# A change to a kernel

A Trainium2 kernel in raw Bass. Each change is traced through the code before it is run; then its result is given, and at the end why.

## The inputs

The reference program's inputs, by name, type and shape:

~~~text
x: float32 [32, 64, 128]
ctx_1024: float32 [32, 1601, 128]
mask_BxS2_bk0: bool [32, 1601]
L0_xattn_ln_x_g: float32 [128]
L0_xattn_ln_x_b: float32 [128]
L0_xattn_ln_l_g: float32 [128]
L0_xattn_ln_l_b: float32 [128]
L0_xattn_Wq: float32 [128, 1024]
L0_xattn_Wkv: float32 [128, 2048]
L0_xattn_Wout: float32 [1024, 128]
L0_xattn_ln_o_g: float32 [128]
L0_xattn_ln_o_b: float32 [128]
L0_attn_Wq: float32 [128, 128]
L0_attn_bq: float32 [128]
L0_attn_Wk: float32 [128, 128]
L0_attn_bk: float32 [128]
L0_attn_Wv: float32 [128, 128]
L0_attn_bv: float32 [128]
L0_attn_Wo: float32 [128, 128]
L0_attn_bo: float32 [128]
L0_attn_slopes: float32 [16]
L0_ffn_clip_x: float32 [1]
L0_ffn_clip_down: float32 [1]
L0_ffn_w_gate: float32 [352, 128]
L0_ffn_w_up: float32 [352, 128]
L0_ffn_w_down: float32 [128, 352]
~~~

## The kernel

This version passes the check below. Parts that the changes do not touch are left out, as marked.

~~~python
from contextlib import ExitStack
import numpy as np
import concourse.bass as bass
from concourse import mybir
F32 = mybir.dt.float32
F16 = mybir.dt.float16
BF16 = mybir.dt.bfloat16
U8 = mybir.dt.uint8
I32 = mybir.dt.int32
ALU = mybir.AluOpType
ACT = mybir.ActivationFunctionType
AX = mybir.AxisListType
B, M, N, D, H, E = 32, 64, 1601, 128, 16, 64
HQ = H * M
PAIRS = B // 2
P = 128
HALF = HQ // 2
LAG = 2
RING = 4
SRING = 2
EPS = 1e-5
AH, AE = 16, 8
FF = 352
FC = [(0, 128), (128, 128), (256, 96)]
TOK = B * M
# ... lines 26 to 29 left out
class Plan:
    def __init__(self, first, at):
        self.FIRST, self.KEYS = first, N - first
        self.FULL = self.KEYS // P
# ... lines 34 to 40 stand in the diff
        self.JOB_MAX = self.JOB_THI + self.GROUPS
        self.JOB_TLO = self.JOB_MAX + 8 * self.PARTS
        self.JOB_MT = self.JOB_TLO + self.GROUPS
# ... lines 44 to 51 stand in the diff
        return [j for j, step in enumerate(self.at["Q"]) if step == t]
    def max_jobs(self, t):
        j0 = self.JOB_MAX + sum(u for w, u in self.at["MAX"].items() if w < t)
        return range(j0, j0 + self.at["MAX"].get(t, 0))
WHOLE = Plan(0, dict(
    STATS={0: (0, 5), 1: (5, 9), 2: (9, 13)}, AGGR=3, RSTD=4, XHAT=6, MASK=7,
    XLO={8: (0, 3), 9: (3, 6), 10: (6, 9), 11: (9, 11), 12: (11, 13)}, ONES=13,
# ... lines 59 to 73 stand in the diff
    with es:
        sb = lambda name, shape, dt: es.enter_context(nc.sbuf_tensor(name, shape, dt))
        def happened(value):
            return not isinstance(value, int) or value > 0
        s_a_hi = es.enter_context(nc.semaphore("a_hi"))
        s_amax_ready = es.enter_context(nc.semaphore("amax_ready"))
        s_consts = es.enter_context(nc.semaphore("consts"))
# ... lines 81 to 107 left out
        s_ident = es.enter_context(nc.semaphore("ident"))
# ... lines 109 to 111 left out
        s_in_lat = es.enter_context(nc.semaphore("in_lat"))
# ... lines 113 to 121 left out
        s_jobs_made = es.enter_context(nc.semaphore("jobs_made"))
        s_jobs_taken = es.enter_context(nc.semaphore("jobs_taken"))
        s_kexp_ready = es.enter_context(nc.semaphore("kexp_ready"))
        s_lat_loaded = es.enter_context(nc.semaphore("lat_loaded"))
        s_lat_moments = es.enter_context(nc.semaphore("lat_moments"))
        s_lat_rstd = es.enter_context(nc.semaphore("lat_rstd"))
        s_lat_stored = es.enter_context(nc.semaphore("lat_stored"))
        s_lat_ve = es.enter_context(nc.semaphore("lat_ve"))
        s_lhat_ready = es.enter_context(nc.semaphore("lhat_ready"))
        s_lnT_ready = es.enter_context(nc.semaphore("lnT_ready"))
        s_lt_ready = es.enter_context(nc.semaphore("lt_ready"))
        s_mask32_ready = es.enter_context(nc.semaphore("mask32_ready"))
# ... lines 134 to 155 left out
        s_scores_ready = es.enter_context(nc.semaphore("scores_ready"))
# ... lines 157 to 161 left out
        s_setup_dve = es.enter_context(nc.semaphore("setup_dve"))
        s_setup_made = es.enter_context(nc.semaphore("setup_made"))
# ... lines 164 to 167 left out
        s_smax_ready = es.enter_context(nc.semaphore("smax_ready"))
# ... lines 169 to 171 left out
        s_tsc_shifted = es.enter_context(nc.semaphore("tsc_shifted"))
        s_uc_copied = es.enter_context(nc.semaphore("uc_copied"))
        s_ul_copied = es.enter_context(nc.semaphore("ul_copied"))
        s_un_ready = es.enter_context(nc.semaphore("un_ready"))
        s_up_made = es.enter_context(nc.semaphore("up_made"))
        s_values_done = es.enter_context(nc.semaphore("values_done"))
# ... lines 178 to 192 left out
        s_ctx_loaded = [es.enter_context(nc.semaphore(f"ctx_loaded{k}")) for k in range(2)]
        lnT_dram = nc.dram_tensor("lnT_dram", [2, D, TOK], F16).ap()
        ltT_dram = nc.dram_tensor("ltT_dram", [2, D, TOK], F16).ap()
        lt_dram = nc.dram_tensor("lt_dram", [TOK, 2, D], F16).ap()
        den_dram = nc.dram_tensor("den_dram", [2, HQ], F32).ap()
        raw = sb("raw", [P, 2, WHOLE.CH, D], F32)
        xt_h = sb("xt_h", [P, 2, WHOLE.CH, D], F16)
        xt_l = sb("xt_l", [P, 2, WHOLE.CH, D], F16)
        xtT_h = sb("xtT_h", [P, 2, WHOLE.CH * P], F16)
        xtT_l = sb("xtT_l", [P, 2, WHOLE.CH * P], F16)
        qkc_h = sb("qkc_h", [P, 2, HQ], F16)
        qkc_l = sb("qkc_l", [P, 2, HQ], F16)
        qkl_h = sb("qkl_h", [P, HQ], F16)
        qkl_l = sb("qkl_l", [P, HQ], F16)
        mrow = sb("mrow", [1, HQ], F16)
        mT = sb("mT", [8, P], F16)
        mx = sb("mx", [P, 8, 4], F32)
        negm = sb("negm", [P, 8], F32)
        maskbias = sb("maskbias", [P, 2, WHOLE.CH], F32)
        p32 = sb("p32", [P, RING, HALF], F32)
        p_h = sb("p_h", [P, RING, HALF], F16)
# ... lines 214 to 220 stand in the diff
        rstd = sb("rstd", [P, WHOLE.CH], F32)
        a_h = sb("a_h", [P, 2, H, D], F16)
        a_l = sb("a_l", [P, 2, H, D], F16)
        b_w = sb("b_w", [P, 2, H, D], F32)
# ... lines 225 to 240 left out
        wvF = [words(6144, 8, D), words(7168, 8, D)]
        fold_map = words(8192, 4, D)
        wout_sb = words(10240, 8, D)
        lat = words(11264, PAIRS, D)
# ... lines 245 to 251 stand in the diff
        fwd = words(11520, FF)
        diag = words(11872, D)
        lnT_all = x2_all[:, :, :].rearrange("p a b -> p (a b)").bitcast(F16).rearrange("p (a b) -> p a b", a=2)
        ltT_all = xf_all[:, :, :].rearrange("p a b -> p (a b)").bitcast(F16).rearrange("p (a b) -> p a b", a=2)
# ... lines 256 to 258 left out
        un = words(6144, 2, H, 2 * M)
        kexp = words(10240, 2, AH, M)
        tsc = words(12288, AH, M)
# ... lines 262 to 273 left out
        onesrow = sb("onesrow", [1, WHOLE.CH * P], F16)
# ... lines 275 to 278 left out
        rows = {k: sb(f"row_{k}", [P, D], F32) for k in ("go", "bo", "abo", "abv")}
# ... lines 280 to 288 left out
        early = sb("early", [P, 2], F32)
# ... lines 290 to 315 left out
        sst = sb("sst", [P, PAIRS, 6], F32)
        smv = sb("smv", [P, PAIRS, 2], F32)
        sve = sb("sve", [P, PAIRS], F32)
        srs = sb("srs", [P, PAIRS], F32)
        smax = sb("smax", [P, AH], F32)
        sden = sb("sden", [P, 8, 2], F32)
        cx = sb("cx", [P, D], F32)
# ... lines 323 to 330 stand in the diff
        def setup_done(kind, k):
            q = SETUP.index((kind, k))
            who = LAST[kind]
            return {"act": s_setup_act, "dve": s_setup_dve}[who], sum(LAST[j] == who for j, _ in SETUP[:q + 1])
        def setup_bank(kind, k):
            return bank[SETUP.index((kind, k)) % 8]
        def setup_made(kind, k):
            return SETUP.index((kind, k)) + 1
        def head_of(hg, c):
            return 2 * (4 * (hg // 2) + c) + hg % 2
        def heads_of(t, k):
            cl, hg = divmod(k, 4)
            return t[:, cl, 8 * (hg // 2) + hg % 2:8 * (hg // 2) + 8:2, :]
        by_head = lambda bk: bk[:, :].rearrange("p (h d) -> p h d", h=4)
# ... lines 345 to 353 left out
        def slot_of(plan, k, t):
            return (k * plan.STEPS + t) % RING
# ... lines 356 to 359 left out
        def drain_pairs(plan, tail):
# ... lines 361 to 366 left out
        block = es.enter_context(nc.Block())
        @block.sync
        def _(sp):
# ... lines 370 to 382 stand in the diff
                sp.wait_ge(s_jobs_taken, n * plan.JOBS + plan.JOBS)
                sp.dma_start(mrow[0:1, :], mT[:, :]).then_inc(s_shift_loaded, 16)
                sp.dma_start(qkc_h[127:128, par, :], mT[:, :]).then_inc(s_shift_loaded, 16)
            def den_rows(b, par):
                sp.wait_ge(s_ul_copied, 2 * b + 2)
                sp.wait_ge(s_uc_copied, 2 * b + 2)
# ... lines 389 to 482 left out
        def _(pool):
# ... lines 484 to 492 left out
            g.affine_select(out=ident[:, :], in_=ident[:, :], pattern=[[-1, P]], compare_op=ALU.not_equal,
                            fill=1.0, base=0, channel_multiplier=1).then_inc(s_ident, 1)
# ... lines 495 to 503 left out
            g.memset(onesrow[:, :], 1.0)
            g.memset(xt_l[:, :, :, 127:128], 0.0)
            g.memset(vblk[:, :, :, :], 0.0).then_inc(s_pool_c, 1)
# ... lines 507 to 514 stand in the diff
                pool.wait_ge(s_lat_ve, r + 1)
                g.tensor_tensor(srs[:, :], sve[:, :], nhalf[:, :], ALU.pow).then_inc(s_lat_rstd, 1)
            masked, count = setup_done("mask", WHOLE)
            pool.wait_ge(masked, count)
            def prep(plan, n, par, t):
                at, CH = plan.at, plan.CH
                if t == at["RSTD"]:
                    pool.wait_ge(s_ctx_moments, n + 1)
                    g.tensor_tensor(ve[:, 0:CH], mv[:, 0:CH, 1], epsrow[:, 0:CH], ALU.add).then_inc(s_ctx_ve, 1)
                    pool.wait_ge(s_ctx_ve, n + 1)
                    g.tensor_tensor(rstd[:, 0:CH], ve[:, 0:CH], nhalf[:, 0:CH], ALU.pow).then_inc(s_ctx_rstd, 1)
                if t == at["MASK"]:
                    pool.wait_ge(s_xt_hi_ready, n + 1)
                    g.tensor_copy(xt_h[:, par, 0:CH, 127:128], maskT16[plan][:, bass.ds(n, 1), :].rearrange("p o c -> p c o")).then_inc(s_mask_col, 1)
                    g.tensor_copy(maskbias[:, par, 0:CH], maskT32[plan][:, bass.ds(n, 1), :].rearrange("p o c -> p (o c)")).then_inc(s_maskbias_ready, 1)
# ... lines 530 to 534 left out
                if t == at["ONES"]:
                    pool.wait_ge(s_jobs_made, n * plan.JOBS + plan.JOB_THI + plan.GROUPS)
                    g.tensor_tensor(xt_h[:, par, 0:CH, 127], ones[:, 0:CH], ones[:, 0:CH], ALU.mult).then_inc(s_ones_col, 1)
# ... lines 538 to 544 stand in the diff
                at = plan.at
                if s in (at["P0"], at["P1"]):
                    r = (at["P0"], at["P1"]).index(s)
                    pool.wait_ge(s_moments_a, p * 2 + r + 1)
                    g.tensor_tensor(sve[:, r:r + 1], smv[:, r:r + 1, 1], epsrow[:, 0:1], ALU.add).then_inc(s_ve_a, 1)
                    pool.wait_ge(s_ve_a, p * 2 + r + 1)
                    g.tensor_tensor(srs[:, r:r + 1], sve[:, r:r + 1], nhalf[:, 0:1], ALU.pow).then_inc(s_rstd_a, 1)
                if s in at["KEXP"]:
                    k = at["KEXP"].index(s)
                    pool.wait_ge(s_qk_ready, p + 1)
                    if happened(2 * p):
# ... lines 556 to 564 stand in the diff
                    pool.wait_ge(s_ve_b, p + 1)
                    g.tensor_tensor(srs[:, 2:3], sve[:, 2:3], nhalf[:, 0:1], ALU.pow).then_inc(s_rstd_b, 1)
            def attention(plan):
# ... lines 568 to 581 left out
                drain_pairs(plan, tail)
# ... lines 583 to 588 left out
        def _(act):
# ... lines 590 to 597 left out
            for kind, k in SETUP:
                bk = setup_bank(kind, k)
                if kind in ("wq", "wk", "wv"):
                    act.wait_ge(s_setup_made, setup_made(kind, k))
                    dst = wqT if kind == "wq" else (wkF if kind == "wk" else wvF)[k // 2]
# ... lines 603 to 607 left out
                if kind == "ltT":
                    act.wait_ge(s_setup_made, setup_made(kind, k))
                    a.activation(ltT_all[:, k // 2, 1024 * (k % 2):1024 * (k % 2) + 1024], bk[:, :].bitcast(F16), ACT.Copy).then_inc(s_setup_act, 1)
                if kind == "A":
                    act.wait_ge(s_setup_made, setup_made(kind, k))
                    a.activation(heads_of(a_h, k), by_head(bk), ACT.Copy).then_inc(s_a_hi, 1)
                if kind == "B":
                    act.wait_ge(s_setup_made, setup_made(kind, k))
                    a.activation(heads_of(b_w, k), by_head(bk), ACT.Copy).then_inc(s_setup_act, 1)
            def late_weights(s):
# ... lines 618 to 620 left out
                if s == LATE["awT"]:
                    act.wait_ge(s_late_made, 1)
                    a.activation(awT[:, :, :].rearrange("p k d -> p (k d)"), abank[0][:, :], ACT.Copy).then_inc(s_late_act, 1)
            def prep(plan, n, par, t):
                for j in plan.query_jobs(t):
                    act.wait_ge(s_jobs_made, n * plan.JOBS + plan.JOB_Q + j + 1)
                    col = slice(HALF * (j % 2), HALF * (j % 2) + HALF)
                    if j < 2:
# ... lines 629 to 649 stand in the diff
                a.activation(p_h[0:r, slot, :], p32[0:r, slot, :], ACT.Copy).then_inc(s_probs_hi_ready, 1)
            def copy_context_part(plan, b, h):
                act.wait_ge(s_values_done, b * plan.STEPS + plan.STEPS - 1 + h)
                if happened(b):
# ... lines 654 to 660 stand in the diff
            def tail(plan, p, s):
                at = plan.at
                if s == at["XHT_OUT"]:
                    act.wait_ge(s_attn_a, p * 3 + 2)
                    a.activation(xhT[:, :], abank[0][:, 0:P], ACT.Copy).then_inc(s_xhT_ready, 1)
                if s == at["QKV_OUT"]:
# ... lines 667 to 670 left out
                    a.activation(kT[:, :], abank[0][:, P:2 * P], ACT.Identity, bias=cols["bk"][:, :]).then_inc(s_qk_ready, 1)
                if s == at["EXP"]:
                    act.wait_ge(s_tsc_shifted, p + 1)
                    flat = tsc[:, :, :].rearrange("p h k -> p (h k)")
                    a.activation(flat, flat, ACT.Exp).then_inc(s_sprobs_ready, 1)
                if s in at["PT_OUT"]:
                    m = at["PT_OUT"].index(s)
                    act.wait_ge(s_attn_b, p * 7 + 3 + m)
                    a.activation(pT[:, 4 * m:4 * m + 4, :].rearrange("p h q -> p (h q)"), abank[1][:, :], ACT.Copy).then_inc(s_pT_ready, 1)
                if s == at["CXT_OUT"]:
                    act.wait_ge(s_attn_b, p * 7 + 6)
                    a.activation(cxT[:, :], abank[1][:, 0:P], ACT.Copy).then_inc(s_cxT_ready, 1)
            def attention(plan):
                for t in range(plan.STEPS):
                    prep(plan, 0, 0, t)
                def body(i, since, last):
                    for s in range(2 * plan.STEPS):
                        k, t = divmod(s, plan.STEPS)
                        b = i * 2 + k
                        probs(plan, i, k, t)
# ... lines 691 to 698 stand in the diff
                        if not since:
                            late_weights(s)
                body(0, 0, False)
# ... lines 702 to 708 left out
                drain_pairs(plan, tail)
# ... lines 710 to 733 left out
        def _(pe):
            mm = nc.tensor.matmul
# ... lines 736 to 738 left out
            for q, (kind, k) in enumerate(SETUP):
# ... lines 740 to 754 left out
                if kind == "early":
                    pe.wait_ge(s_early_max, 1)
                    op = nc.tensor.transpose(bk[0:1, 0:B], early[0:B, 0:1], ident[0:B, 0:B])
                if kind == "mask":
# ... lines 759 to 766 stand in the diff
                    for c in range(4):
                        op = nc.tensor.transpose(bk[:, c * P:c * P + P], lat[:, 4 * k + c, :], ident[:, :])
                if kind == "ltT":
# ... lines 770 to 772 left out
                if kind in ("A", "B"):
                    cl, hg = divmod(k, 4)
# ... lines 775 to 811 left out
            def job(plan, n, par, j):
                bk, JOBS = jbank[j % 2], plan.JOBS
# ... lines 814 to 816 left out
                if j < plan.JOB_THI:
                    if j == 0:
                        pe.wait_ge(s_lnT_loaded, 16 * n + 16)
                    cl, hf = divmod(j, 2)
                    for h in range(8):
                        col, hh = slice(h * M, h * M + M), 8 * hf + h
# ... lines 823 to 825 left out
                elif j < plan.JOB_MAX or plan.JOB_TLO <= j < plan.JOB_MT:
# ... lines 827 to 832 left out
                    src = xt_h if hi else xt_l
                    c0 = 8 * ((j - plan.JOB_THI) if hi else (j - plan.JOB_TLO))
                    for c in range(c0, min(c0 + 8, plan.CH)):
                        op = nc.tensor.transpose(bk[:, :].bitcast(F16)[:, (c - c0) * P:(c - c0) * P + P], src[:, par, c, :], ident16[:, :])
                elif j < plan.JOB_TLO:
                    hq_tile, part = divmod(j - plan.JOB_MAX, plan.PARTS)
# ... lines 839 to 845 stand in the diff
                    else:
                        rest = plan.KEYS - 512 * part
                        mm(bk[:, 0:rest], qkc_h[:, par, col], xtT_h[:, par, 512 * part:plan.KEYS], start=True, stop=True)
# ... lines 849 to 852 left out
                op.then_inc(s_jobs_made, 1)
            def prep(plan, n, par, t):
# ... lines 855 to 862 left out
                if t == at["TLO"]:
                    for m in range(plan.GROUPS):
                        job(plan, n, par, plan.JOB_TLO + m)
                if t == at["MT"]:
# ... lines 867 to 909 stand in the diff
                if s in at["PROJ"]:
                    q = at["PROJ"].index(s)
                    if q == 0:
# ... lines 913 to 922 stand in the diff
                    nc.tensor.transpose(abank[0][:, 0:P], xh[:, :], ident[:, :]).then_inc(s_attn_a, 1)
                if s == at["QKV"]:
                    pe.wait_ge(s_xhT_ready, p + 1)
# ... lines 926 to 931 left out
                if s in at["SC"]:
                    hf = at["SC"].index(s)
# ... lines 934 to 1006 left out
            for m in range(12):
# ... lines 1008 to 1015 left out
                mm(bank[2 + m % 3][0:n, :], fwT[:, 0, f0:f0 + n], xqT[:, 512 * tg:512 * tg + 512], start=True, stop=True).then_inc(s_gate_made, 1)
                mm(bank[5 + m % 3][0:n, :], fwT[:, 1, f0:f0 + n], xqT[:, 512 * tg:512 * tg + 512], start=True, stop=True).then_inc(s_up_made, 1)
# ... lines 1018 to 1020 left out
            mm(bank[0][:, P:P + 1], ones[0:1, :], fst[0:1, 5:6], start=True, stop=True).then_inc(s_hgmax_ready, 1)
# ... lines 1022 to 1029 left out
        def _(dve):
            v = nc.vector
            def link(op):
                link.count += 1
# ... lines 1034 to 1044 stand in the diff
            for m, (gain, k) in enumerate((("gx", 0), ("gl", 1), ("gx", 0), ("gl", 1))):
                op = v.tensor_scalar(fold_map[:, m, :], ident[:, :], cols[gain][:, :], fold_col[:, k:k + 1], ALU.mult, ALU.subtract)
            link(op)
# ... lines 1048 to 1081 stand in the diff
                        dve.wait_ge(s_lnT_ready, 2 * k - 2)
                    v.tensor_scalar(lnT32[:, k % 2, :], bk[:, :], cols["gl"][:, :], cols["bl"][:, :], ALU.mult, ALU.add).then_inc(s_setup_dve, 1)
                    dve.wait_ge(s_lnT_ready, 2 * k + 1)
                    op = v.tensor_tensor(lnT_all[:, 1, 512 * k:512 * k + 512], lnT32[:, k % 2, :], lnT_all[:, 0, 512 * k:512 * k + 512], ALU.subtract)
                    op.then_inc(s_lnT_ready, 1)
# ... lines 1087 to 1095 stand in the diff
                link(v.tensor_scalar(tmp, tmp, MAGIC, QMAX, ALU.subtract, ALU.min))
                return v.tensor_scalar(dst, tmp, -QMAX - 1.0, None, ALU.max)
            def late_weights(s):
                if s == 1:
# ... lines 1100 to 1119 left out
                if s in LATE["round"]:
# ... lines 1121 to 1123 left out
                    if gu == 1:
                        round8(fwdq[:, :], fwd, fwd_s[:, 1:2], P, fwd).then_inc(s_fwq_ready, 1)
                        v.tensor_scalar(diag, ident[:, :], fwd_s[:, 0:1], None, ALU.mult).then_inc(s_diag_ready, 1)
                if s in LATE["fwT"]:
                    k = LATE["fwT"].index(s)
                    dve.wait_ge(s_late_made, 2 + k)
                    v.tensor_copy(fwT[:, k, :], abank[1 - k][:, :].bitcast(BF16)[:, 0:FF]).then_inc(s_late_dve, 1)
                if s == LATE["fwdT"]:
                    dve.wait_ge(s_late_made, 4)
                    v.tensor_copy(fwdT[:, 0:2, :].rearrange("p c d -> p (c d)"), abank[1][:, :].bitcast(BF16)[:, 0:2 * P])
                    v.tensor_copy(fwdT[0:96, 2, :], abank[1][0:96, :].bitcast(BF16)[:, 2 * P:3 * P]).then_inc(s_late_dve, 1)
                if s == LATE["wdrow"]:
                    dve.wait_ge(s_late_made, 5)
                    v.tensor_copy(wdrow[:, :], abank[0][:, 0:D]).then_inc(s_late_dve, 1)
            def prep(plan, n, par, t):
# ... lines 1139 to 1145 stand in the diff
                        v.bn_stats(st[:, c, :], raw[:, par, c, :])
                if t == at["AGGR"]:
                    dve.drain()
                    for c in range(CH):
                        op = v.bn_aggr(mv[:, c, :], st[:, c, :])
                    op.then_inc(s_ctx_moments, 1)
                if t == at["XHAT"]:
# ... lines 1153 to 1157 left out
                    if happened((n - 1) * plan.STEPS):
                        dve.wait_ge(s_values_done, (n - 1) * plan.STEPS)
                    v.tensor_copy(xt_h[:, par, 0:CH, 0:127], raw[:, par, 0:CH, 0:127]).then_inc(s_xt_hi_ready, 1)
                for j in plan.query_jobs(t):
                    dve.wait_ge(s_jobs_made, n * JOBS + plan.JOB_Q + j + 1)
                    dve.wait_ge(s_qk_hi, 4 * n + j + 1)
                    col = slice(HALF * (j % 2), HALF * (j % 2) + HALF)
                    if j < 2:
                        op = v.scalar_tensor_tensor(qkc_l[:, par, col], jbank[j % 2][:, :], ident[:, 127:128], qkc_h[:, par, col], ALU.add, ALU.subtract)
                    else:
                        op = v.tensor_tensor(qkl_l[:, col], jbank[j % 2][:, :], qkl_h[:, col], ALU.subtract)
                    op.then_inc(s_jobs_taken, 1)
                if t in (at["THI_OUT"], at["TLO"]):
                    dst, j0 = (xtT_h, plan.JOB_THI) if t == at["THI_OUT"] else (xtT_l, plan.JOB_TLO)
                    for m in range(plan.GROUPS):
                        dve.wait_ge(s_jobs_made, n * JOBS + j0 + m + 1)
                        n_of = min(8, CH - 8 * m) * P
                        v.tensor_copy(dst[:, par, 8 * m * P:8 * m * P + n_of], jbank[(j0 + m) % 2][:, :].bitcast(F16)[:, 0:n_of]).then_inc(s_jobs_taken, 1)
                for j in plan.max_jobs(t):
                    dve.wait_ge(s_jobs_made, n * JOBS + j + 1)
                    hq_tile, part = divmod(j - plan.JOB_MAX, plan.PARTS)
                    width = 512 if part < plan.PARTS - 1 else plan.KEYS - 512 * part + M
                    v.tensor_reduce(mx[:, hq_tile, part:part + 1], jbank[j % 2][:, 0:width], AX.X, ALU.max).then_inc(s_jobs_taken, 1)
                if t == max(at["MAX"]):
                    dve.wait_ge(s_jobs_taken, n * JOBS + plan.JOB_TLO)
                    v.tensor_reduce(negm[:, :], mx[:, :, 0:plan.PARTS], AX.X, ALU.max, negate=True).then_inc(s_negm_ready, 1)
                if t == at["MT"]:
                    dve.wait_ge(s_jobs_made, n * JOBS + plan.JOB_MT + 1)
# ... lines 1186 to 1196 stand in the diff
                if t == plan.at["RDEN"]:
                    dve.wait_ge(s_den_col, 32 * b + 32)
                    if happened(b):
                        dve.wait_ge(s_den_stored, 16 * b)
# ... lines 1201 to 1217 left out
            def tail(plan, p, s):
# ... lines 1219 to 1238 left out
                if s == at["VBLK"]:
                    v.tensor_tensor(x1b[:, :], x1[:, :], rows["abo"][:, :], ALU.add)
                    dve.wait_ge(s_qk_ready, p + 1)
                    for half in range(2):
                        rws = slice(64 * half, 64 * half + 64)
                        for k in range(2):
                            src = abank[0][rws, (2 + k) * P:(3 + k) * P].rearrange("p (a b e) -> p a b e", b=2, e=AE)[:, :, half, :]
# ... lines 1246 to 1248 left out
                if s in at["ALIBI"]:
                    hf = at["ALIBI"].index(s)
                    dve.wait_ge(s_attn_b, p * 7 + 1 + hf)
                    v.scalar_tensor_tensor(tsc[:, 8 * hf:8 * hf + 8, :], abank[1][:, :].rearrange("p (h k) -> p h k", k=M), AE ** -0.5,
                                           alibi[:, 8 * hf:8 * hf + 8, :], ALU.mult, ALU.add).then_inc(s_self_scores, 1)
# ... lines 1254 to 1259 stand in the diff
                    v.reciprocal(sden[:, :, :].unsqueeze(3), src[:, :, :, AE:AE + 1]).then_inc(s_sden_ready, 1)
                    dve.wait_ge(s_sden_ready, p + 1)
                    v.tensor_tensor(cx[:, :].rearrange("p (a b e) -> p a b e", b=2, e=AE), src[:, :, :, 0:AE],
                                    sden[:, :, :].unsqueeze(3).to_broadcast([P, 8, 2, AE]), ALU.mult).then_inc(s_cx_ready, 1)
                if s == at["X2"]:
                    dve.wait_ge(s_attn_b, p * 7 + 7)
                    v.tensor_tensor(x2[:, :], abank[1][:, 0:D], x1b[:, :], ALU.add).then_inc(s_x2_ready, 1)
                    dve.wait_ge(s_x2_ready, p + 1)
                    moments(x2[:, :], 2).then_inc(s_moments_b, 1)
                if s == at["XF"]:
# ... lines 1270 to 1274 left out
                    v.tensor_reduce(amax[:, bass.ds(p, 1)], xf, AX.X, ALU.max, apply_absolute_value=True).then_inc(s_pair_done, 1)
# ... lines 1276 to 1365 left out
~~~

## The check

Each version is built for the chip and then run in the instruction-level simulator with its race detector on. The run must end, and the outputs must be finite and agree with the reference within bounds. A version can fail by a data race, a semaphore race, a deadlock, NaN or inf, wrong values, a read of memory that it has not written, or a refusal by the build. The simulator fills memory that was never written with NaN and refuses most reads of bytes that still belong to an earlier tile.

## Change 1, to the kernel above

~~~diff
--- before.py
+++ after.py
@@ -34,7 +34,13 @@
         self.TAIL = self.KEYS - self.FULL * P
         self.CH = self.FULL + 1
         self.TILES = self.CH + 1
-        self.STEPS = 2 * self.TILES
+        self.PAIRED = self.TAIL <= 64
+        self.CTX_DMAS = 3 if self.PAIRED else 2
+        self.LAT = 1 if self.PAIRED else 2
+        self.steps = []
+        for tile in range(self.TILES):
+            self.steps += [(tile, None)] if self.PAIRED and tile < 2 else [(tile, 0), (tile, 1)]
+        self.STEPS = len(self.steps)
         self.GROUPS = -(-self.CH // 8)
         self.PARTS = self.KEYS // 512 + 1
         self.JOB_Q, self.JOB_THI = 0, 4
@@ -44,8 +50,9 @@
         self.JOBS = self.JOB_MT + 1
         self.at = at
         self.POOL_LO = [t for t in range(self.STEPS) if t not in at["DVE_LO"]]
-    def rows(self, tile):
-        return M if tile == 0 else self.TAIL if tile == 1 else P
+    def rows(self, t):
+        tile, half = self.steps[t]
+        return P if half is None or tile > 1 else (M, self.TAIL)[tile]
     def chunk(self, tile):
         return self.CH - 1 if tile == 1 else tile - 2
     def query_jobs(self, t):
@@ -59,15 +66,15 @@
     Q=[2, 3, 4, 5], THI=8, THI_OUT=9, MAX={**{t: 3 for t in range(11, 21)}, 21: 2}, TLO=22, MT=24,
     DVE_LO=[4, 5, 6, 7], RDEN=8, UN=12,
     PROJ=[14, 15, 16, 17], M0=19, P0=19, X1=21, M1=22, P1=23, XH=24, XHT=25, XHT_OUT=26, QKV=27, QKV_OUT=28,
-    VBLK=29, KEXP=[30, 31], SC=[34, 36], ALIBI=[35, 37], SHIFT=38, EXP=40, PT=[41, 43], PT_OUT=[42, 44],
+    VBLK=29, KEXP=[30, 31], SC=[34, 36], ALIBI=[35, 37], EXP=40, PT=[41, 43], PT_OUT=[42, 44],
     PV=45, CX=47, CXT=48, CXT_OUT=49, WO=50, X2=51, P2=51, XF=53))
 WINDOW = Plan(N - 448, dict(
     STATS={0: (0, 4)}, AGGR=0, RSTD=0, XHAT=1, MASK=1, XLO={2: (0, 4)}, ONES=3,
-    Q=[0, 0, 1, 1], THI=2, THI_OUT=2, MAX={3: 3, 4: 3, 5: 2}, TLO=6, MT=6,
-    DVE_LO=[1, 9], RDEN=5, UN=9,
-    PROJ=[10, 11, 12, 13], M0=14, P0=15, X1=16, M1=16, P1=17, XH=18, XHT=19, XHT_OUT=19, QKV=20, QKV_OUT=20,
-    VBLK=21, KEXP=[21, 22], SC=[24, 26], ALIBI=[25, 27], SHIFT=29, EXP=30, PT=[31, 32], PT_OUT=[31, 32],
-    PV=33, CX=34, CXT=35, CXT_OUT=35, WO=36, X2=37, P2=38, XF=39))
+    Q=[0, 0, 1, 1], THI=2, THI_OUT=2, MAX={3: 3, 4: 3, 5: 2}, TLO=5, MT=5,
+    DVE_LO=[1, 7], RDEN=3, UN=6,
+    PROJ=[7, 8], M0=9, P0=10, X1=11, M1=11, P1=12, XH=13, XHT=14, XHT_OUT=14, QKV=15, QKV_OUT=15,
+    VBLK=16, KEXP=[16, 17], SC=[18, 20], ALIBI=[19, 21], EXP=22, PT=[23, 24], PT_OUT=[23, 24],
+    PV=25, CX=26, CXT=27, CXT_OUT=27, WO=28, X2=29, P2=30, XF=31))
 def program(nc, x, ctx, mask, lnx_g, lnx_b, lnl_g, lnl_b, wq, wkv, wout, lno_g, lno_b,
             a_wq, a_bq, a_wk, a_bk, a_wv, a_bv, a_wo, a_bo, slopes, clip_x, clip_d, w_gate, w_up, w_down, out):
     es = ExitStack()
@@ -214,7 +221,7 @@
         p_l = sb("p_l", [P, RING, HALF], F16)
         lnT = sb("lnT", [P, 2, M], F16)
         ltT = sb("ltT", [P, 2, 2, M], F16)
-        lt = sb("lt", [M, 2, 2, D], F16)
+        lt = sb("lt", [P, 2, 2, D], F16)
         st = sb("st", [P, WHOLE.CH, 6], F32)
         mv = sb("mv", [P, WHOLE.CH, 2], F32)
         ve = sb("ve", [P, WHOLE.CH], F32)
@@ -245,7 +252,7 @@
         lt_hi = words(13312, 1024).bitcast(F16).rearrange("p (a b) -> p a b", a=PAIRS)
         lt_lo = xtT_l[:, :, :].rearrange("p a b -> p (a b)")[:, 0:2048].rearrange("p (a b) -> p a b", a=PAIRS)
         lnT32 = xtT_h[:, :, :].rearrange("p a b -> p (a b)").bitcast(F32)[:, 0:1024].rearrange("p (a b) -> p a b", a=2)
-        mask32 = p32[0:B, :, :].rearrange("p a b -> p (a b)")[:, 0:N]
+        mask32 = p32[0:B, :, :].rearrange("p a b -> p (a b)")[:, 0:N + M]
         mask8 = qkl_l[:, :].bitcast(U8)[0:B, 0:N]
         fw = words(10240, 768).rearrange("p (g c n) -> p g c n", g=2, c=3)
         aw = words(11008, 4, D)
@@ -323,8 +330,8 @@
         cxT = sb("cxT", [P, D], F32)
         bank = [es.enter_context(nc.psum_tensor(f"bank{k}", [P, 512], F32)) for k in range(8)]
         ubank, sbank, jbank, abank = bank[0:2], bank[2:4], bank[4:6], bank[6:8]
-        SETUP = ([("wq", 0), ("wq", 1), ("early", 0)] + [("wk", k) for k in range(4)] + [("wv", k) for k in range(4)]
-                 + [("B", k) for k in range(8)] + [("A", k) for k in range(8)]
+        SETUP = ([("wq", 0), ("wq", 1), ("early", 0)] + [("wk", k) for k in range(4)] + [("A", k) for k in range(8)]
+                 + [("wv", k) for k in range(4)] + [("B", k) for k in range(8)]
                  + [("lnT", k) for k in range(4)] + [("mask", WINDOW), ("mask", WHOLE)] + [("ltT", k) for k in range(4)])
         LAST = {"wq": "act", "wk": "act", "wv": "act", "B": "act", "ltT": "act",
                 "early": "dve", "A": "dve", "mask": "dve", "lnT": "dve"}
@@ -370,13 +377,15 @@
             def load_ctx(plan, b, par):
                 mid = plan.FIRST + plan.FULL * P
                 sp.dma_start(raw[:, par, 0:plan.FULL, :], ctx[bass.ds(b, 1), plan.FIRST:mid, :].rearrange("o (p c) d -> (o p) c d", c=plan.FULL)).then_inc(s_ctx_loaded[par], 16)
-                sp.dma_start(raw[0:plan.TAIL, par, plan.FULL, :], ctx[bass.ds(b, 1), mid:N, :].rearrange("o p d -> (o p) d")).then_inc(s_ctx_loaded[par], 16)
+                for half in range(2 if plan.PAIRED else 1):
+                    sp.dma_start(raw[M * half:M * half + plan.TAIL, par, plan.FULL, :], ctx[bass.ds(b, 1), mid:N, :].rearrange("o p d -> (o p) d")).then_inc(s_ctx_loaded[par], 16)
             def load_queries(n):
                 sp.dma_start(lnT[:, :, :], lnT_dram[:, :, bass.ds(n * M, M)].rearrange("s d q -> d s q")).then_inc(s_lnT_loaded, 16)
             def load_latents(n, par):
                 cols_of = bass.ds(n * M, M)
                 sp.dma_start(ltT[:, par, :, :], ltT_dram[:, :, cols_of].rearrange("s d q -> d s q")).then_inc(s_lat_loaded, 16)
-                sp.dma_start(lt[:, par, :, :], lt_dram[cols_of, :, :]).then_inc(s_lat_loaded, 16)
+                for half in range(2):
+                    sp.dma_start(lt[M * half:M * half + M, par, :, :], lt_dram[cols_of, :, :]).then_inc(s_lat_loaded, 16)
             def load_rows(plan, n, par):
                 sp.wait_ge(s_jobs_made, n * plan.JOBS + plan.JOB_TLO)
                 sp.dma_start(xtT_h[127:128, par, 0:plan.CH * P], onesrow[:, 0:plan.CH * P]).then_inc(s_shift_loaded, 16)
@@ -507,8 +516,8 @@
             for plan in (WHOLE, WINDOW):
                 g.memset(maskT16[plan][:, :, :], 0.0)
                 g.memset(maskT32[plan][:, :, :], 0.0)
-            g.memset(early[:, :], 0.0)
             g.memset(hmax[:, :], 0.0).then_inc(s_consts, 1)
+            pool.wait_ge(s_consts, 1)
             for r in range(2):
                 pool.wait_ge(s_lat_moments, r + 1)
                 g.tensor_tensor(sve[:, :], smv[:, :, 1], epsrow[:, :], ALU.add).then_inc(s_lat_ve, 1)
@@ -538,7 +547,7 @@
             def rest(plan, i, k, t):
                 if t in plan.at["DVE_LO"]:
                     return
-                gg, r, slot = (i * 2 + k) * plan.STEPS + t, plan.rows(t // 2), slot_of(plan, k, t)
+                gg, r, slot = (i * 2 + k) * plan.STEPS + t, plan.rows(t), slot_of(plan, k, t)
                 pool.wait_ge(s_probs_hi_ready, gg + 1)
                 g.tensor_tensor(p_l[0:r, slot, :], p32[0:r, slot, :], p_h[0:r, slot, :], ALU.subtract).then_inc(s_probs_lo_pool, 1)
             def tail(plan, p, s):
@@ -556,9 +565,6 @@
                         pool.wait_ge(s_self_scores, 2 * p)
                     g.tensor_tensor(kexp[:, k, :, :], kT[:, k * M:k * M + M].unsqueeze(1).to_broadcast([P, AH, M]),
                                     blockmask[:, :].unsqueeze(2).to_broadcast([P, AH, M]), ALU.mult).then_inc(s_kexp_ready, 1)
-                if s == at["SHIFT"]:
-                    pool.wait_ge(s_smax_ready, p + 1)
-                    g.tensor_tensor(tsc[:, :, :], tsc[:, :, :], smax[:, :].unsqueeze(2).to_broadcast([P, AH, M]), ALU.subtract).then_inc(s_tsc_shifted, 1)
                 if s == at["P2"]:
                     pool.wait_ge(s_moments_b, p + 1)
                     g.tensor_tensor(sve[:, 2:3], smv[:, 2:3, 1], epsrow[:, 0:1], ALU.add).then_inc(s_ve_b, 1)
@@ -629,21 +635,21 @@
                         a.activation(qkc_h[:, par, col], jbank[j % 2][:, :], ACT.Identity, bias=ident[:, 127:128]).then_inc(s_qk_hi, 1)
                     else:
                         if j == 2 and happened(n):
-                            act.wait_ge(s_scores_ready, (n - 1) * plan.STEPS + 2)
+                            act.wait_ge(s_scores_ready, (n - 1) * plan.STEPS + plan.LAT)
                         a.activation(qkl_h[:, col], jbank[j % 2][:, :], ACT.Copy).then_inc(s_qk_hi, 1)
             def probs(plan, i, k, t):
                 b = i * 2 + k
-                gg, tile, r, slot = b * plan.STEPS + t, t // 2, plan.rows(t // 2), slot_of(plan, k, t)
+                gg, tile, r, slot = b * plan.STEPS + t, plan.steps[t][0], plan.rows(t), slot_of(plan, k, t)
                 act.wait_ge(s_scores_ready, gg + 1)
                 formed, count = rest_done(plan, b, t, RING)
                 if happened(count):
                     act.wait_ge(formed, count)
-                if t == 2:
+                if t == plan.LAT:
                     act.wait_ge(s_maskbias_ready, b + 1)
                 bias = zrow[0:r, :] if tile == 0 else maskbias[0:r, k, plan.chunk(tile):plan.chunk(tile) + 1]
                 a.activation(p32[0:r, slot, :], sbank[t % SRING][0:r, :], ACT.Exp, bias=bias).then_inc(s_probs_ready, 1)
             def heads(plan, i, k, t):
-                gg, r, slot = (i * 2 + k) * plan.STEPS + t, plan.rows(t // 2), slot_of(plan, k, t)
+                gg, r, slot = (i * 2 + k) * plan.STEPS + t, plan.rows(t), slot_of(plan, k, t)
                 act.wait_ge(s_probs_ready, gg + 1)
                 if happened(gg - RING + 1):
                     act.wait_ge(s_values_done, gg - RING + 1)
@@ -654,7 +660,7 @@
                     act.wait_ge(s_un_ready, b)
                 a.activation(u_c[:, HALF * h:HALF * h + HALF], ubank[h][:, :], ACT.Copy).then_inc(s_uc_copied, 1)
             def copy_latents_part(plan, b, k, h):
-                act.wait_ge(s_values_done, b * plan.STEPS + h + 1)
+                act.wait_ge(s_values_done, b * plan.STEPS + min(h + 1, plan.LAT))
                 if happened(b - 1):
                     act.wait_ge(s_un_ready, b - 1)
                 a.activation(u_l[:, k, HALF * h:HALF * h + HALF], ubank[h][:, :], ACT.Copy).then_inc(s_ul_copied, 1)
@@ -691,8 +697,9 @@
                         heads(plan, i, k, t)
                         if t in (LAG - 2, LAG - 1) and (since or k == 1):
                             copy_context_part(plan, b - 1, t - LAG + 2)
-                        if t in (LAG, LAG + 1):
-                            copy_latents_part(plan, b, k, t - LAG)
+                        for h in range(2):
+                            if t == LAG + min(h, plan.LAT - 1):
+                                copy_latents_part(plan, b, k, h)
                         if not (last and k == 1):
                             prep(plan, b + 1, 1 - k, t)
                         background(plan, i, since, s, tail)
@@ -759,8 +766,8 @@
                     pe.wait_ge(s_mask32_ready, 1)
                     mid = k.FIRST + k.FULL * P
                     for c in range(k.CH):
-                        src = mask32[:, k.FIRST + c:mid:k.FULL] if c < k.FULL else mask32[:, mid:N]
-                        n = P if c < k.FULL else k.TAIL
+                        n = P if c < k.FULL or k.PAIRED else k.TAIL
+                        src = mask32[:, k.FIRST + c:mid:k.FULL] if c < k.FULL else mask32[:, mid:mid + n]
                         op = nc.tensor.transpose(bk[0:n, c * B:c * B + B], src, ident[0:B, 0:B])
                 if kind == "lnT":
                     pe.wait_ge(s_lhat_ready, 2)
@@ -839,7 +846,7 @@
                     if j == plan.JOB_MAX:
                         pe.wait_ge(s_qk_hi, 4 * n + 4)
                         pe.wait_ge(s_jobs_taken, n * JOBS + plan.JOB_MAX)
-                        pe.wait_ge(s_lat_loaded, 32 * n + 32)
+                        pe.wait_ge(s_lat_loaded, 48 * n + 48)
                     col = slice(hq_tile * P, hq_tile * P + P)
                     if part < plan.PARTS - 1:
                         op = mm(bk[:, :], qkc_h[:, par, col], xtT_h[:, par, 512 * part:512 * part + 512], start=True, stop=True)
@@ -867,43 +874,52 @@
                     job(plan, n, par, plan.JOB_MT)
             def scores(plan, i, k, t):
                 b = i * 2 + k
-                gg, tile, hf = b * plan.STEPS + t, t // 2, t % 2
-                r, bk = plan.rows(tile), sbank[t % SRING]
+                gg, (tile, half) = b * plan.STEPS + t, plan.steps[t]
+                bk = sbank[t % SRING]
                 if t == 0:
                     pe.wait_ge(s_jobs_taken, b * plan.JOBS + plan.JOBS)
                     pe.wait_ge(s_shift_loaded, 48 * b + 48)
                 if happened(gg - SRING + 1):
                     pe.wait_ge(s_probs_ready, gg - SRING + 1)
-                col = slice(HALF * hf, HALF * hf + HALF)
+                r = M if half is None else plan.rows(t)
+                parts = [(bk[r * hf:r * hf + r, :] if half is None else bk[0:r, :], slice(HALF * hf, HALF * hf + HALF))
+                         for hf in ((0, 1) if half is None else (half,))]
                 if tile == 0:
-                    mm(bk[0:r, :], ltT[:, k, 0, :], qkl_h[:, col], start=True, stop=False)
-                    mm(bk[0:r, :], ltT[:, k, 0, :], qkl_l[:, col], start=False, stop=False)
-                    mm(bk[0:r, :], ltT[:, k, 1, :], qkl_h[:, col], start=False, stop=False)
-                    op = mm(bk[0:r, :], onesrow[0:1, 0:r], mrow[0:1, col], start=False, stop=True)
+                    keys_h, keys_l, q_h, q_l = ltT[:, k, 0, :], ltT[:, k, 1, :], qkl_h, qkl_l
                 else:
                     at = slice(plan.chunk(tile) * P, plan.chunk(tile) * P + r)
-                    mm(bk[0:r, :], xtT_h[:, k, at], qkc_h[:, k, col], start=True, stop=False)
-                    mm(bk[0:r, :], xtT_h[:, k, at], qkc_l[:, k, col], start=False, stop=False)
-                    op = mm(bk[0:r, :], xtT_l[:, k, at], qkc_h[:, k, col], start=False, stop=True)
+                    keys_h, keys_l, q_h, q_l = xtT_h[:, k, at], xtT_l[:, k, at], qkc_h[:, k, :], qkc_l[:, k, :]
+                for dst, col in parts:
+                    op = mm(dst, keys_h, q_h[:, col], start=True, stop=False)
+                for dst, col in parts:
+                    op = mm(dst, keys_h, q_l[:, col], start=False, stop=False)
+                for dst, col in parts:
+                    op = mm(dst, keys_l, q_h[:, col], start=False, stop=tile > 0)
+                if tile == 0:
+                    for dst, col in parts:
+                        op = mm(dst, onesrow[0:1, 0:r], mrow[0:1, col], start=False, stop=True)
                 op.then_inc(s_scores_ready, 1)
             def values(plan, b, k, t):
-                tile, hf = t // 2, t % 2
-                r, slot, bk = plan.rows(tile), slot_of(plan, k, t), ubank[t % 2]
+                tile, half = plan.steps[t]
+                slot = slot_of(plan, k, t)
                 formed, count = rest_done(plan, b, t, 0)
                 pe.wait_ge(formed, count)
-                if tile == 0:
-                    if happened(2 * b - 1 + hf):
-                        pe.wait_ge(s_uc_copied, 2 * b - 1 + hf)
-                    v_h, v_l = lt[:, k, 0, :], lt[:, k, 1, :]
-                else:
-                    c = plan.chunk(tile)
-                    v_h, v_l = xt_h[0:r, k, c, :], xt_l[0:r, k, c, :]
+                halves = (0, 1) if half is None else (half,)
+                if tile == 0 and happened(2 * b - 1 + max(halves)):
+                    pe.wait_ge(s_uc_copied, 2 * b - 1 + max(halves))
                 if tile == 1:
-                    pe.wait_ge(s_ul_copied, 2 * b + hf + 1)
+                    pe.wait_ge(s_ul_copied, 2 * b + max(halves) + 1)
                     pe.wait_ge(s_ones_col, b + 1)
-                mm(bk[:, :], v_h, p_h[0:r, slot, :], start=tile < 2, stop=False)
-                mm(bk[:, :], v_l, p_h[0:r, slot, :], start=False, stop=False)
-                op = mm(bk[:, :], v_h, p_l[0:r, slot, :], start=False, stop=tile in (0, plan.TILES - 1))
+                r = M if half is None else plan.rows(t)
+                parts = [(ubank[hf], slice(r * hf, r * hf + r) if half is None else slice(0, r)) for hf in halves]
+                c = plan.chunk(tile)
+                v_h, v_l = (lt[:, k, 0, :], lt[:, k, 1, :]) if tile == 0 else (xt_h[:, k, c, :], xt_l[:, k, c, :])
+                for bk, at in parts:
+                    mm(bk[:, :], v_h[at, :], p_h[at, slot, :], start=tile < 2, stop=False)
+                for bk, at in parts:
+                    mm(bk[:, :], v_l[at, :], p_h[at, slot, :], start=False, stop=False)
+                for bk, at in parts:
+                    op = mm(bk[:, :], v_h[at, :], p_l[at, slot, :], start=False, stop=tile in (0, plan.TILES - 1))
                 op.then_inc(s_values_done, 1)
             def tail(plan, p, s):
                 at = plan.at
@@ -913,10 +929,11 @@
                         pe.wait_ge(s_un_ready, 2 * p + 2)
                         if happened(p):
                             pe.wait_ge(s_vblk_ready, p)
-                    for m in range(8 * q, 8 * q + 8):
+                    share = 2 * H // len(at["PROJ"])
+                    for m in range(share * q, share * q + share):
                         cl, h = divmod(m, H)
-                        op = mm(abank[0][:, 0:D], un[:, cl, h, :], b_w[:, cl, h, :], start=m == 0, stop=m == 31)
-                    if q == 3:
+                        op = mm(abank[0][:, 0:D], un[:, cl, h, :], b_w[:, cl, h, :], start=m == 0, stop=m == 2 * H - 1)
+                    if s == at["PROJ"][-1]:
                         op.then_inc(s_attn_a, 1)
                 if s == at["XHT"]:
                     pe.wait_ge(s_xh_ready, p + 1)
@@ -1034,11 +1051,25 @@
                 op.then_inc(s_dve_link, 1)
                 dve.wait_ge(s_dve_link, link.count)
             link.count = 0
+            dve.wait_ge(s_in_lat, 16)
+            def lat_moments():
+                for c in range(PAIRS):
+                    op = v.bn_stats(sst[:, c, :], lat[:, c, :])
+                link(op)
+                for c in range(PAIRS):
+                    op = v.bn_aggr(smv[:, c, :], sst[:, c, :])
+                op.then_inc(s_lat_moments, 1)
+            def lat_centred():
+                for c in range(PAIRS):
+                    op = v.tensor_scalar(lat[:, c, :], lat[:, c, :], smv[:, c, 0:1], srs[:, c:c + 1], ALU.subtract, ALU.mult)
+                return op
+            lat_moments()
             dve.wait_ge(s_in_small, 5 * 16)
-            dve.wait_ge(s_consts, 1)
-            v.tensor_copy(mask32[:, :], mask8[:, :]).then_inc(s_mask32_ready, 1)
+            v.tensor_copy(mask32[:, N:N + M], mask8[:, N - M:N])
+            v.tensor_copy(mask32[:, 0:N], mask8[:, :]).then_inc(s_mask32_ready, 1)
             dve.wait_ge(s_mask32_ready, 1)
             v.tensor_reduce(early[0:B, 0:1], mask32[:, 0:WINDOW.FIRST], AX.X, ALU.max).then_inc(s_early_max, 1)
+            dve.wait_ge(s_ident, 1)
             v.tensor_tensor(fold_col[:, 0:1], cols["gx"][:, :], ident[:, 127:128], ALU.mult)
             v.tensor_tensor(fold_col[:, 1:2], cols["gl"][:, :], ident[:, 127:128], ALU.mult)
             link(v.tensor_tensor(fold_col[:, 2:3], cols["bl"][:, :], cols["bx"][:, :], ALU.subtract))
@@ -1048,34 +1079,27 @@
             for m, shift in ((1, fold_col[:, 2:3]), (2, cols["bx"][:, :]), (3, cols["bl"][:, :])):
                 op = v.tensor_copy(fold_map[:, m, 127:128], shift)
             op.then_inc(s_maps_ready, 1)
+            dve.wait_ge(s_lat_rstd, 1)
+            lat_centred().then_inc(s_lhat_ready, 1)
+            dve.wait_ge(s_lhat_ready, 1)
+            lat_moments()
             dve.wait_ge(s_setup_made, setup_made("early", 0))
             link(v.tensor_reduce(early[0:1, 1:2], setup_bank("early", 0)[0:1, 0:B], AX.X, ALU.max))
             link(v.tensor_copy(early_flag[0:1, :], early[0:1, 1:2]))
             v.memset(lt_hi[:, :, 127:128], 1.0).then_inc(s_early_ready, 1)
             v.memset(lt_lo[:, :, 127:128], 0.0).then_inc(s_setup_dve, 1)
-            for r in range(2):
-                if r == 0:
-                    dve.wait_ge(s_in_lat, 16)
-                for c in range(PAIRS):
-                    op = v.bn_stats(sst[:, c, :], lat[:, c, :])
-                link(op)
-                for c in range(PAIRS):
-                    op = v.bn_aggr(smv[:, c, :], sst[:, c, :])
-                op.then_inc(s_lat_moments, 1)
-                dve.wait_ge(s_lat_rstd, r + 1)
-                for c in range(PAIRS):
-                    op = v.tensor_scalar(lat[:, c, :], lat[:, c, :], smv[:, c, 0:1], srs[:, c:c + 1], ALU.subtract, ALU.mult)
-                op.then_inc(s_lhat_ready, 1)
-                dve.wait_ge(s_lhat_ready, r + 1)
+            for k in range(8):
+                dve.wait_ge(s_setup_made, setup_made("A", k))
+                dve.wait_ge(s_a_hi, k + 1)
+                v.tensor_tensor(heads_of(a_l, k), by_head(setup_bank("A", k)), heads_of(a_h, k), ALU.subtract).then_inc(s_setup_dve, 1)
+            dve.wait_ge(s_lat_rstd, 2)
+            lat_centred().then_inc(s_lhat_ready, 1)
+            dve.wait_ge(s_lhat_ready, 2)
             v.tensor_copy(lt_hi[:, :, 0:127], lat[:, :, 0:127]).then_inc(s_lt_ready, 1)
             dve.wait_ge(s_lt_ready, 1)
             v.tensor_tensor(lt_lo[:, :, 0:127], lat[:, :, 0:127], lt_hi[:, :, 0:127], ALU.subtract).then_inc(s_lt_ready, 1)
             for kind, k in SETUP:
                 bk = setup_bank(kind, k)
-                if kind == "A":
-                    dve.wait_ge(s_setup_made, setup_made(kind, k))
-                    dve.wait_ge(s_a_hi, k + 1)
-                    v.tensor_tensor(heads_of(a_l, k), by_head(bk), heads_of(a_h, k), ALU.subtract).then_inc(s_setup_dve, 1)
                 if kind == "lnT":
                     dve.wait_ge(s_setup_made, setup_made(kind, k))
                     if k >= 2:
@@ -1087,9 +1111,10 @@
                 if kind == "mask":
                     dve.wait_ge(s_setup_made, setup_made(kind, k))
                     view = lambda r, c0, c1: bk[0:r, c0 * B:c1 * B].rearrange("p (c b) -> p b c", b=B)
+                    tail = P if k.PAIRED else k.TAIL
                     for dst, neg in ((maskT16[k], NEG16), (maskT32[k], NEG32)):
                         v.tensor_scalar(dst[:, :, 0:k.FULL], view(P, 0, k.FULL), 1.0, -neg, ALU.subtract, ALU.mult)
-                        op = v.tensor_scalar(dst[0:k.TAIL, :, k.FULL:k.CH], view(k.TAIL, k.FULL, k.CH), 1.0, -neg, ALU.subtract, ALU.mult)
+                        op = v.tensor_scalar(dst[0:tail, :, k.FULL:k.CH], view(tail, k.FULL, k.CH), 1.0, -neg, ALU.subtract, ALU.mult)
                     op.then_inc(s_setup_dve, 1)
             def round8(dst, src, inv, rws, tmp):
                 link(v.tensor_scalar(tmp, src, inv, MAGIC, ALU.mult, ALU.add))
@@ -1139,7 +1164,7 @@
                 at, CH, JOBS = plan.at, plan.CH, plan.JOBS
                 if t in at["STATS"]:
                     if t == 0:
-                        dve.wait_ge(s_ctx_loaded[par], ctx_count(n, par))
+                        dve.wait_ge(s_ctx_loaded[par], ctx_count(plan, n, par))
                         if happened(n):
                             dve.wait_ge(s_ctx_rstd, n)
                     for c in range(*at["STATS"][t]):
@@ -1186,11 +1211,11 @@
                     if happened(48 * n):
                         dve.wait_ge(s_shift_loaded, 48 * n)
                     v.tensor_copy(mT[:, :], jbank[plan.JOB_MT % 2][0:8, 0:P]).then_inc(s_jobs_taken, 1)
-            def ctx_count(n, par):
-                return (n - par) * 16 + 32
+            def ctx_count(plan, n, par):
+                return (n - par) * 8 * plan.CTX_DMAS + 16 * plan.CTX_DMAS
             def rest(plan, i, k, t):
                 if t in plan.at["DVE_LO"]:
-                    gg, r, slot = (i * 2 + k) * plan.STEPS + t, plan.rows(t // 2), slot_of(plan, k, t)
+                    gg, r, slot = (i * 2 + k) * plan.STEPS + t, plan.rows(t), slot_of(plan, k, t)
                     dve.wait_ge(s_probs_hi_ready, gg + 1)
                     v.tensor_tensor(p_l[0:r, slot, :], p32[0:r, slot, :], p_h[0:r, slot, :], ALU.subtract).then_inc(s_probs_lo_dve, 1)
             def normalise(plan, b, par, t, pair):
@@ -1254,6 +1279,8 @@
                     if hf == 1:
                         dve.wait_ge(s_self_scores, 2 * p + 2)
                         v.tensor_reduce(smax[:, :], tsc[:, :, :], AX.X, ALU.max).then_inc(s_smax_ready, 1)
+                        dve.wait_ge(s_smax_ready, p + 1)
+                        v.tensor_tensor(tsc[:, :, :], tsc[:, :, :], smax[:, :].unsqueeze(2).to_broadcast([P, AH, M]), ALU.subtract).then_inc(s_tsc_shifted, 1)
                 if s == at["CX"]:
                     dve.wait_ge(s_attn_b, p * 7 + 5)
                     src = abank[1][:, 0:8 * 18].rearrange("p (a b e) -> p a b e", b=2, e=AE + 1)
~~~

### Trace

1. The diff, hunk by hunk.
- Plan: adds `PAIRED`, `CTX_DMAS`, `LAT`, `steps`; `STEPS` is now the list length; `rows` takes a step.
- Schedules: `SHIFT` goes; WINDOW's `TLO`, `MT`, `DVE_LO`, `RDEN`, `UN`, `PROJ` and the tail steps move.
- `lt` becomes 128 partitions; `mask32` becomes N+M wide; `SETUP` puts A before wv and B.
- SP: a third ctx DMA when paired; a third latents DMA always.
- Pool: no `early` memset; waits on `s_consts`; the `tsc` shift is removed.
- ACT: `LAT` in waits and in the latents copy.
- PE: mask transpose width, `s_lat_loaded` 48, paired `scores` and `values`, `PROJ` share.
- DVE: the latents setup is reordered, a mask tail copy, `ctx_count`, the shift moved in.

2. Plan numbers. WHOLE: KEYS 1601, FULL 12, TAIL 65, so `PAIRED` is false, STEPS 28, LAT 2. WINDOW: FIRST 1153, KEYS 448, FULL 3, TAIL 64, CH 4, TILES 5, paired. Its steps are (0,None), (1,None), (2,0), (2,1), (3,0), (3,1), (4,0), (4,1), so STEPS is 8. For WINDOW, GROUPS is 1 and PARTS is 448//512+1 = 1. Hence jobs 0-3 are queries, 4 is THI, 5-12 are MAX, JOB_TLO = 13, JOB_MT = 14, JOBS = 15.

3. Growth. `lt` on 64 partitions already reserved its bytes along every partition, so the total does not grow. `mask32` needs 1665 of the 2048 words of `p32`, which fits.

4. Mask tail. mid = 1153+384 = 1537, and `mask32[:, mid:mid + n]` with n = 128 ends at 1665. Who writes 1601:1665? `v.tensor_copy(mask32[:, N:N + M], mask8[:, N - M:N])` does, with keys 1537..1600, the same keys as the first half. DVE then writes `maskT32` rows 0:128 of chunk 3, so `maskbias[0:128, ...]` is right for both halves. Closed.

5. Counts. Paired ctx loads give 48 per batch of one parity: `ctx_count` is 48 at n = par and 2*24+48 = 96 two batches later. Latents give 48 per batch in either plan, against `48 * n + 48`. Both match.

6. Paired scores. Outputs go to `bk[0:64]` and `bk[64:128]`, both with start. Does the second start clear the first's bits? The Trainium skill's PSUM page makes the zero region the bank times the 32-partition quadrants written, so quadrants 2-3 are separate from 0-1. Closed. In tile 1, `at` is 384:448, which matches r = 64.

7. Paired values. Rows 0:64 go to `ubank[0]` and rows 64:128 to `ubank[1]`; the two row tiles write different banks. `lt[64:128]` is filled by the second DMA and the `xt_h` tail rows by the third ctx DMA. For b = 0 the tile 0 wait is `happened(0)`, which is skipped; for b = 1 it asks 2, the two context copies of batch 0. ACT copies both latents halves at t = 2 after count b*8+1, and PE's tile 1 waits for 2b+2. This order closes without a cycle.

8. Setup. A occupies places 7-14. DVE signals `s_setup_dve` for early, then A, then lnT and mask, the same order as `SETUP`. DVE's second `lat_moments` follows `s_lhat_ready` 1, hence `s_lat_rstd` 1, so Pool has read `smv` by then. Pool's second round waits for moments 2, after `srs` was used. Only `early[0:B, 0:1]` and `early[0:1, 1:2]` are read, and both are written first. The dropped `s_consts` wait is covered for the maskT writes, since Pool waits for consts before the first `s_lat_rstd`. Closed.

9. The shift on DVE waits for `s_smax_ready` p+1 after the reduce, and `EXP` (22) comes after `ALIBI` (21). Closed. `PROJ` with two entries takes 16 heads each, m = 0..31, and signals at the last entry. Closed.

10. The job schedule in WINDOW. `MAX={3: 3, 4: 3, 5: 2}` stays while `TLO=5, MT=5`. `max_jobs(3)` is jobs 5,6,7; `max_jobs(4)` is 8,9,10; `max_jobs(5)` is 11,12. Step 5 now also holds TLO, job 13, and MT, job 14. In the old schedule TLO stood alone at 6, and in WHOLE it stands at 22 after MAX ends at 21. Does each engine handle MAX and TLO in the same order within one step?

11. DVE's `prep` at t = 5, n = 0. The first matching branch is `if t in (at["THI_OUT"], at["TLO"])`, with j0 = 13. It executes `dve.wait_ge(s_jobs_made, n * JOBS + j0 + m + 1)`, which is `s_jobs_made` ≥ 14. Only after it comes `for j in plan.max_jobs(t)`, which takes jobs 11 and 12. On arrival DVE has taken jobs 0..10, so `s_jobs_taken` is 11.

12. PE's `prep` at t = 5. The TLO and MT branches are the last in the function, so MAX is in the omitted lines before them; PE makes 11, 12, then 13. Job 13 uses `jbank[13 % 2]` = `jbank[1]`, the bank holding job 11. Its reuse wait is in the omitted lines 814-816. Safe reuse of two banks requires job 11 taken, `s_jobs_taken` ≥ 12. No other engine takes MAX jobs.

13. The cycle. PE can make 11 (bank 1, after job 9 is taken) and 12 (bank 0, after job 10 is taken), reaching `s_jobs_made` = 13. PE then needs `s_jobs_taken` ≥ 12 for job 13, while DVE stands at `s_jobs_made` ≥ 14 before it will take 11. Each waits for the other. Could another increment help? The printed `s_jobs_taken` increments are all DVE's, behind this wait, and its queue runs in order. The first occurrence is in the prologue `for t in range(plan.STEPS): prep(plan, 0, 0, t)`, before any scores. Without the reuse wait, job 13 would overwrite job 11 unread, but a kernel that hands out two banks job by job must have that wait.

14. Other step shares. THI and THI_OUT share step 2 with no MAX there, and queries end at step 1. MT at step 5 comes after MAX on DVE, so only TLO is out of order. `LATE` is omitted, so whether its steps fit 16 instead of 20 cannot be told.

15. Weighing. The paired tiles, masks, counts and setup reordering close. The TLO/MAX inversion on DVE is certain on every schedule whenever the WINDOW branch runs. WHOLE is free of it, so a pass would need inputs that never take WINDOW. The forecast is a hang between PE at job 13 and DVE at its TLO wait, in WINDOW's prologue.

Verdict before the run: it deadlocks (chance of passing: 6 in 100).

### Result

The version deadlocked.

~~~text
DeadlockException: Deadlock detected!
simulate(): machine quiescent with 26 timeline(s) still parked — deadlock:
  core 0 I-103: parked on SemWait { wait: SyncWait { sync_type: semaphore, id: 145, ant_name: Some("jobs_taken"), wait_mode: sem_ge_imm, wait_value: Some(15), wait_reg: None }, receive_overhead_ns: 0 }
  core 0 I-12023: parked on SemWait { wait: SyncWait { sync_type: semaphore, id: 144, ant_name: Some("jobs_made"), wait_mode: sem_ge_imm, wait_value: Some(14), wait_reg: None }, receive_overhead_ns: 7 }
  core 0 I-1931: parked on SemWait { wait: SyncWait { sync_type: semaphore, id: 178, ant_name: Some("scores_ready"), wait_mode: sem_ge_imm, wait_value: Some(1), wait_reg: None }, receive_overhead_ns: 8 }
[cut]
~~~

## Trying a fix

Steps 11 to 13 found it: `jobs_made` 14 is DVE's early TLO wait, `jobs_taken` 15 SP's wait and `scores_ready` 1 ACT's; PE's wait is cut. `TLO=5` set it off. DVE must take MAX before TLO; reordering its branches keeps the shortened schedule.

~~~diff
--- before.py
+++ after.py
@@ -1193,10 +1193,4 @@
                         op = v.tensor_tensor(qkl_l[:, col], jbank[j % 2][:, :], qkl_h[:, col], ALU.subtract)
                     op.then_inc(s_jobs_taken, 1)
-                if t in (at["THI_OUT"], at["TLO"]):
-                    dst, j0 = (xtT_h, plan.JOB_THI) if t == at["THI_OUT"] else (xtT_l, plan.JOB_TLO)
-                    for m in range(plan.GROUPS):
-                        dve.wait_ge(s_jobs_made, n * JOBS + j0 + m + 1)
-                        n_of = min(8, CH - 8 * m) * P
-                        v.tensor_copy(dst[:, par, 8 * m * P:8 * m * P + n_of], jbank[(j0 + m) % 2][:, :].bitcast(F16)[:, 0:n_of]).then_inc(s_jobs_taken, 1)
                 for j in plan.max_jobs(t):
                     dve.wait_ge(s_jobs_made, n * JOBS + j + 1)
@@ -1207,4 +1201,10 @@
                     dve.wait_ge(s_jobs_taken, n * JOBS + plan.JOB_TLO)
                     v.tensor_reduce(negm[:, :], mx[:, :, 0:plan.PARTS], AX.X, ALU.max, negate=True).then_inc(s_negm_ready, 1)
+                if t in (at["THI_OUT"], at["TLO"]):
+                    dst, j0 = (xtT_h, plan.JOB_THI) if t == at["THI_OUT"] else (xtT_l, plan.JOB_TLO)
+                    for m in range(plan.GROUPS):
+                        dve.wait_ge(s_jobs_made, n * JOBS + j0 + m + 1)
+                        n_of = min(8, CH - 8 * m) * P
+                        v.tensor_copy(dst[:, par, 8 * m * P:8 * m * P + n_of], jbank[(j0 + m) % 2][:, :].bitcast(F16)[:, 0:n_of]).then_inc(s_jobs_taken, 1)
                 if t == at["MT"]:
                     dve.wait_ge(s_jobs_made, n * JOBS + plan.JOB_MT + 1)
~~~

DVE now takes jobs 11 and 12, forms `negm` at `s_jobs_taken` 13, then takes 13 and 14, in PE's order. THI_OUT shares no step with MAX in either plan, so WHOLE keeps its order. No count or space changes. The hang came in the prologue, so the paired steps in the body have not yet run; the left-out `LATE` steps and SP order could still hide a fault. Passing is more likely than not. Chance of passing: 68 in 100.

The patched version passed the check.

The pass confirms that DVE's order was the fault: the patch cures it, keeps `TLO=5` and gives up nothing of the change. It adds no wait; only DVE's TLO copy moves behind MAX and `negm`. That this is "PE's order" rests on left-out lines, as does the prologue as the place of the hang. The patched version was not run on a chip.

## Why change 1 failed

The rule comes from the code: an in-order queue must not wait for a job whose bank only its own later instructions free. Before the change the schedules protected the block's place: MAX ended at step 5 with TLO at 6 in WINDOW, and WHOLE has 21 and 22. A chip would hang too, since the Trainium skill's PSUM page makes the VectorE queue strict FIFO.

The trace in hindsight. The forecast before the run was right, and step 11 decided it. Step 10 has one false phrase: "TLO stood alone at 6". The earlier WINDOW schedule reads `TLO=6, MT=6`; what it kept apart was MAX, which ended at 5. Step 7 is wrong that the third ctx DMA fills the `xt_h` tail rows: it fills rows of `raw`, from which DVE's copy fills columns 0 to 126 of `xt_h`; the forecast did not turn on it. Steps 12 and 13 relied on left-out lines for PE's job order and bank-reuse wait; the deadlock, and its cure by order alone, support both. The pass of the patched version supports the closings of paired tiles, counts and setup order in the simulator, and shows that the doubt over `LATE` in step 14 caused no failure in the check.

To carry over. When a schedule change puts two kinds of job that share alternating banks into one step, compare the order in which the producer makes them with the order in which the consumer's code takes them.
